# A change to a kernel

A Trainium2 kernel in raw Bass. Each change is traced through the code before it is run; then its result is given, and at the end why.

## The inputs

From the reference program:

~~~python
kernel_name = 'mk_gnn_preln_d4_gnn_r8_1a58f6'
~~~

The reference program's inputs, by name, type and shape:

~~~text
x: float32 [1250, 512]
src: int32 [40000]
dst: int32 [40000]
edge_attr_20: float32 [40000, 20]
edge_attr_4: float32 [40000, 4]
edge_type_32: int32 [40000]
edge_weight: float32 [40000]
edge_weight1: float32 [40000, 1]
L0_gnn_bases: float32 [8, 512, 512]
L0_gnn_w_comp: float32 [32, 8]
L0_gnn_h_bias: float32 [512]
L1_gnn_W1: float32 [512, 512]
L1_gnn_b1: float32 [512]
L1_gnn_W2: float32 [512, 512]
L1_gnn_b2: float32 [512]
L2_gnn_w_in2f_s: float32 [128, 32]
L2_gnn_w_in2f_v: float32 [128, 32]
L2_gnn_W1: float32 [20, 32]
L2_gnn_b1: float32 [32]
L2_gnn_W2: float32 [32, 192]
L2_gnn_b2: float32 [192]
L2_gnn_w_f2o1_s: float32 [64, 128]
L2_gnn_w_f2o1_v: float32 [64, 128]
L2_gnn_w_f2o2_s: float32 [128, 128]
L2_gnn_w_f2o2_v: float32 [128, 128]
L3_gnn_label: int32 [1]
L3_gnn_W1_l: float32 [512, 512]
L3_gnn_W1_r: float32 [512, 512]
L3_gnn_b1: float32 [512]
L3_gnn_W2_l: float32 [512, 512]
L3_gnn_W2_r: float32 [512, 512]
L3_gnn_b2: float32 [512]
~~~

## The kernel

This version passes the check below. Parts that the changes do not touch are left out, as marked.

~~~python
import concourse.bass as bass
from concourse import mybir
from contextlib import ExitStack
P = 128
NODES, FEAT, EDGES = 1250, 512, 40000
BLOCKS = -(-NODES // P)
LAST = NODES - (BLOCKS - 1) * P
HALF = BLOCKS // 2
KIN = FEAT // P
CHUNKS = 320
REAL_CHUNKS = -(-EDGES // P)
TAIL = EDGES - (REAL_CHUNKS - 1) * P
BASES, RELS = 8, 32
WIN = 12
WINDOWS = -(-NODES // WIN)
DSTP = WINDOWS * WIN + 4
AWIN = WIN * BLOCKS
HOTW = max(P, AWIN)
SPREAD = BASES * WIN
FULL_QUADS = REAL_CHUNKS // 4
REST = REAL_CHUNKS - 4 * FULL_QUADS
RING = 8
# ... lines 23 to 28 stand in the diff
SLOTS = RADIALS * QUAD * QUAD * P
ROW = 32
ZROW = 128
FILLS = 21
YCOL, RCUT, DSTC, SRCC = 20, 24, 25, 26
# ... lines 34 to 63 left out
def graph_layers(nc, src, dst, dst_next, etype, norm, attr, x, bases, w_comp, h_bias, g_w1, g_b1, g_w2, g_b2,
                 m_ws, m_wv, m_w1, m_b1, m_w2, m_b2, m_os, m_ov, m_qs, m_qv,
                 s_w1l, s_w1r, s_b1, s_w2l, s_w2r, s_b2, out):
# ... lines 67 to 75 left out
    with ctx:
        def sb(scope, name, shape, dt):
            return scope.enter_context(nc.sbuf_tensor(name, shape, dt))
        def sem(name):
            return ctx.enter_context(nc.semaphore(name))
# ... lines 81 to 85 left out
        src_i = sb(ctx, "src_i", [P, CHUNKS], i32)
# ... lines 87 to 95 left out
        idx_s = sb(ctx, "idx_s", [P, 2, QUAD * QUAD], i32)
# ... lines 97 to 108 left out
        turn = sb(ctx, "turn", [P, 2], f32)
# ... lines 110 to 114 left out
        coef = sb(coef_scope, "coef", [P, CHUNKS, BASES], f32)
# ... lines 116 to 118 left out
        idx = sb(part, "idx", [P, 2, 2 * RING], i32)
        hit = sb(part, "hit", [P, 2, QUAD, WIN], f32)
# ... lines 121 to 127 left out
        spread = sb(shared, "spread", [P, 2, QUAD, BASES, WIN], f32)
# ... lines 129 to 133 left out
        wc_blk = sb(part, "wc_blk", [P, QUAD * BASES], f32)
        wc_part = sb(part, "wc_part", [P, 3, QUAD * BASES], bf16)
# ... lines 136 to 153 left out
        att = sb(part, "att", [P, 2, QUAD, ROW], f32)
        part.close()
        z_scope.close()
# ... lines 157 to 162 stand in the diff
        x_low = [z[:, 2, 0:KIN, m * P:(m + 1) * P] for m in range(HALF)]
        x_add = [z[:, 1, 0:KIN, m * P:(m + 1) * P] for m in range(HALF)]
# ... lines 165 to 186 left out
        py = sb(late, "py", [P, 2, QUAD, 2 * HID], f32)
# ... lines 188 to 195 left out
        wa = sb(late, "wa", [P, KIN, FEAT], f32)
        seg_i = sb(late, "seg_i", [1, PLACES], i32)
        wb = sb(late, "wb", [P, KIN, FEAT], f32)
# ... lines 199 to 205 left out
        at = sb(late, "at", [P, 2, QUAD, QUAD, ROW], f32)
# ... lines 207 to 231 left out
        ps_all = ctx.enter_context(nc.psum_tensor("ps", [P, 8, 512], f32))
        ps = [ps_all[:, i, :] for i in range(8)]
        acc = ps_all[:, 3:8, :].rearrange("p i n -> p (i n)")
        def semaphores(names):
            return [sem(n) for n in names.split()]
        ld_tab, ld_wc, ld_bias, st_h, st_zero, ld_w12, st_u, ld_mp, ld_mq, ld_x1 = semaphores(
            "ld_tab ld_wc ld_bias st_h st_zero ld_w12 st_u ld_mp ld_mq ld_x1")
        ld_x = semaphores("ld_xp0 ld_xp1 ld_xp2 ld_xp3 ld_xp4")
        ld_et, ld_norm, row_ok, sel_ok, et_ok, et_pe, wc_ok, wc_up, wc_low = semaphores(
# ... lines 241 to 247 stand in the diff
        u_in = [sem(f"u_in{i}") for i in range(RING)]
        const, zero_ok, cnt_in, hit_ok, g_o, ga_o, z_zero, z_zero_a, et_hot, win_out, win_pe, cnt_pe, coef_pe, coef_ok, fit_ok = semaphores(
            "const zero_ok cnt_in hit_ok g_o ga_o z_zero z_zero_a et_hot win_out win_pe cnt_pe coef_pe coef_ok fit_ok")
# ... lines 251 to 261 stand in the diff
            "adj_act adj_ok deg_pe deg_ok deg_sq dis_ok bias_ok low_ok")
        h_row, tr_pe, ht_ok, lin_pe, hi_ok, agg_pe, pr_pe, out_ok = semaphores(
            "h_row tr_pe ht_ok lin_pe hi_ok agg_pe pr_pe out_ok")
        u_pe, u_ev, t_pe, t_act, h_pe, h_act, h_ok, w_pe, y_ok, p_ok, v_ok, m_ok, m_pe, agg_ok, pre_ok = semaphores(
            "u_pe u_ev t_pe t_act h_pe h_act h_ok w_pe y_ok p_ok v_ok m_ok m_pe agg_ok pre_ok")
# ... lines 267 to 273 stand in the diff
        def ht_of(q):
            return q if q < BLOCKS else q + TURNED
        OCT = 2 * QUAD
        OCTS = REAL_CHUNKS // OCT
# ... lines 278 to 280 left out
        TILES = BASES * KIN
# ... lines 282 to 284 left out
        assert JOINS[1] + TILES == EARLY and LOWER == EARLY + TILES and REAL_CHUNKS == OCTS * OCT + 1
# ... lines 286 to 292 left out
        def counted(i):
            return max(0, min(REAL_CHUNKS, (i + 1 - COUNT_FROM) * REAL_CHUNKS // COUNTED))
# ... lines 295 to 297 left out
            return len([1 for t, n in ORDERED if t <= s]) - EARLY_N - 1
        LOW_OCT, LOW_APART = counted(tile_end(LOWER + 6)) // OCT + 1, 5
# ... lines 300 to 306 stand in the diff
            with eng.Fori(first, n - last) as i:
                body(i)
            for i in range(n - last, n):
                body(i)
# ... lines 311 to 323 left out
        def loaded(r, rpar):
# ... lines 325 to 329 left out
        def in_reg(eng, value):
            return value if isinstance(value, int) else eng.to_reg(value)
        def after(eng, s, value):
            if not isinstance(value, int) or value > 0:
                eng.wait_ge(s, value)
        block = ctx.enter_context(nc.Block())
        @block.sync
        def _(sp):
            sp.dma_start(dst_i[:, :], dst).then_inc(ld_tab, 16)
            sp.dma_start(src_i[:, :], src).then_inc(ld_tab, 16)
            sp.dma_start(next_i, dst_next).then_inc(ld_next, 16)
# ... lines 341 to 347 left out
            for q in range(QUAD):
                sp.dma_start(wc_blk[RELS * q:RELS * (q + 1), BASES * q:BASES * (q + 1)], w_comp).then_inc(ld_wc, 16)
# ... lines 350 to 353 left out
            for i in range(FILLS):
# ... lines 355 to 358 left out
                sp.dma_start(slots[i * SLOTS // FILLS:(i + 1) * SLOTS // FILLS, :].rearrange(
                                 "(p a r) c -> p a (r c)", p=P, r=ZROW // ROW),
# ... lines 361 to 377 stand in the diff
                sp.dma_start(w1_blk[HID * c:HID * c + RAD, h], m_w1).then_inc(ld_mp, 16)
                sp.dma_start(w2_blk[h, P * c:P * (c + 1)], m_w2).then_inc(ld_mp, 16)
                sp.dma_start(b1_c[h, :], m_b1).then_inc(ld_mp, 16)
            sp.dma_start(b2_f[:, 0, :], m_b2.to_broadcast([3, P])).then_inc(ld_mp, 16)
            def sorted_quad(qn, par):
# ... lines 383 to 386 left out
                sp.dma_start(at[:, par, :, :, :].rearrange("p s c w -> p (s c w)"),
                             slots[bass.ds(qn * QUAD * QUAD * P, QUAD * QUAD * P), :].rearrange(
# ... lines 389 to 392 left out
            sp.dma_start(os_t[0:2 * HID, :], m_os).then_inc(ld_mq, 16)
            for i in range(2):
                sp.dma_start(ov_t[2 * HID * i:2 * HID * (i + 1), :], m_ov).then_inc(ld_mq, 16)
            sp.dma_start(qs_t, m_qs).then_inc(ld_mq, 16)
            sp.dma_start(qv_t, m_qv).then_inc(ld_mq, 16)
            sp.wait_ge(out_ok, AGG[2])
            for t, w in ((wa, s_w1l), (wb, s_w1r)):
                sp.dma_start(t[:, :, :], w.rearrange("(k p) f -> p k f", p=P)).then_inc(ld_w3, 16)
            sp.dma_start(b_a[:, 0:KIN], s_b1).then_inc(ld_w3, 16)
            sp.dma_start(b_b[:, :], s_b2.to_broadcast([P, FEAT])).then_inc(ld_w3, 16)
            def sorted_pair(i):
                for par in range(2):
                    sorted_quad(2 * i + par, par)
# ... lines 406 to 414 stand in the diff
            for par in range(2):
                sp.wait_ge(st_o[par], 16 * BLOCKS // 2)
        @block.scalar
        def _(act):
# ... lines 419 to 426 left out
            def row_slot(q, n):
                after(act, tr_pe, q - RING_H + 1)
# ... lines 429 to 439 left out
            def spread_by_node(lap, banks):
                act.wait_ge(node_pe, lap + 1)
# ... lines 442 to 445 left out
            def turned(lap, to, function):
                for i in range(TURNED):
                    k, (a, b) = i % KIN, GROUPS[i // KIN]
                    act.wait_ge(out_ok, AGG[lap] + i + 1)
# ... lines 450 to 453 left out
            clear(zk[3][:, BLOCKS * FEAT:BASES * DSTP], BASES * DSTP - BLOCKS * FEAT)
            clear(zk[2][:, 0:BASES * DSTP // 2], BASES * DSTP // 2)
# ... lines 456 to 475 left out
            def take_block(m):
                if m < HALF - 1:
                    act.wait_ge(half_pe, m + 1)
# ... lines 479 to 482 left out
            def source_pair(p):
                if p >= PAIRS:
                    act.wait_ge(a_pe, 2 * (p - PAIRS) + 2)
# ... lines 486 to 500 left out
            act.wait_ge(edges_done, 1)
# ... lines 502 to 505 left out
            for t in range(EARLY + KIN, UPPER):
                base_tile(t)
                if t == JOINS[2] + TILES - 1 + KIN:
                    take_block(2)
                    for k in range(2):
                        act.dma_start(w1_t[k], g_w1[k * P:(k + 1) * P, :]).then_inc(ld_w1, 16)
# ... lines 512 to 518 left out
                if t == LOWER + KIN + 2:
                    m = BLOCKS - 1
                    act.dma_start(x_high[m - HALF][0:LAST, :], x[m * P:m * P + LAST, :]).then_inc(ld_xh, 16)
                    for k in range(2, KIN):
                        act.dma_start(w1_t[k], g_w1[k * P:(k + 1) * P, :]).then_inc(ld_w1, 16)
                while pairs <= REAL_CHUNKS // 2 and 2 * (pairs - PAIRS) + 2 <= counted(tile_end(t - KIN + 1) - 1):
                    source_pair(pairs)
                    pairs += 1
            assert pairs == REAL_CHUNKS // 2 + 1
# ... lines 528 to 533 left out
            for i in range(BLOCKS + 4):
# ... lines 535 to 547 left out
                if i >= 4:
                    n = UPPER_FIRST[i - 4]
                    if i == 4:
                        act.wait_ge(deg_ok, 1)
                        nc.scalar.activation(dis[:, :], deg[:, :], ACT.Sqrt, bias=1.0).then_inc(deg_sq, 1)
# ... lines 553 to 561 stand in the diff
            act.wait_ge(ld_w12, 48)
            turned(0, ht, ACT.Relu)
            for n in range(BLOCKS):
# ... lines 565 to 580 left out
            def radial(st, r, par, s8):
# ... lines 582 to 586 left out
                if more(r + 1) and s8 % QUAD == 3:
                    half = (s8 // QUAD + 1) % 2 * QUAD
                    act.wait_ge(near_pe, 2 * (r + 1) + 2)
                    after(act, m_ok, st - 3)
                    nc.scalar.activation(u[:, half:half + QUAD, 0, :], ps[2].rearrange("p (s f) -> p s f", f=P), ACT.Copy)\
                        .then_inc(near_ev, 1)
                if valid(st + 1):
# ... lines 594 to 596 left out
                    after(act, m_ok, st)
# ... lines 598 to 602 left out
                if more(r + 1) and s8 % QUAD == 0:
                    act.wait_ge(t_pe, r + 2)
                    after(act, h_pe, r + 1)
# ... lines 606 to 621 left out
            act.wait_ge(ld_mq, 16 * 5)
# ... lines 623 to 667 left out
            act.wait_ge(ld_w3, 64)
# ... lines 669 to 672 left out
        def _(pool):
# ... lines 674 to 694 left out
            def copy_indices(at_chunk, par):
                nc.gpsimd.tensor_copy(idx[:, par, :], src_i[:, bass.ds(at_chunk, 2 * RING)]).then_inc(idx_ok, 1)
            def gather_lap(i, par, first, chunks=2 * RING):
                at_chunk = i * 4 * RING + par * 2 * RING
                indexed = in_reg(pool, i * 2 + par + 1)
                for c in range(chunks):
                    used = in_reg(pool, at_chunk + c - RING + 1)
                    pool.wait_ge(fit_ok, 1)
                    if not first or c >= RING:
                        pool.wait_ge(z_pe, used)
                    if c == 0:
                        pool.wait_ge(idx_ok, indexed)
                    if c == RING and chunks == 2 * RING:
                        copy_indices(at_chunk + 2 * RING, 1 - par)
                    nc.gpsimd.indirect_dma_start(
                        out=gath[:, c % RING, :], out_offset=None, in_=h_rows,
                        in_offset=bass.IndirectOffsetOnAxis(ap=idx[:, par, c:c + 1], axis=0))\
                        .then_inc(gathered[c % RING], 16)
            def rest_of_program(skip):
                pool.wait_ge(rank_ok, 1)
                pool.wait_ge(st_zero, 16 * FILLS)
                def copy_slots(chunk, turn_of):
                    nc.gpsimd.tensor_copy(idx_s[:, turn_of, :], slot_i[:, bass.ds(chunk, QUAD * QUAD)]).then_inc(att_ok, 1)
                def scatter_lap(i, turn_of, chunks=2 * OCT):
                    copied = in_reg(pool, i + 1)
# ... lines 720 to 736 stand in the diff
                    for turn_of in range(2):
                        scatter_lap(i * 2 + turn_of, turn_of)
# ... lines 739 to 746 stand in the diff
                               allow_small_or_imprecise_dtypes=True)
                nc.gpsimd.memset(w1_blk[:, :], 0.0)
                nc.gpsimd.memset(w2_blk[:, :], 0.0).then_inc(cnt_zero, 1)
                pool.wait_ge(st_u, 16 * BLOCKS)
                def gather_dst(st, par, s8):
                    if not valid(st):
                        return
                    there, used = in_reg(pool, lap16(st, s8)), in_reg(pool, st - RING + 1)
                    pool.wait_ge(st_u, 16 * BLOCKS)
                    pool.wait_ge(ld_at[s8 // QUAD], there)
                    after(pool, m_ok, used)
                    if s8 % QUAD == 1 and not (isinstance(st, int) and st < QUAD):
                        last = (s8 - 2) % RING
                        pool.wait_ge(u_in[last], in_reg(pool, lap_u(st - 2, last, QUAD - skip)))
                        pool.sem_inc(at_free, 1)
                    at_i = at[:, s8 // QUAD, s8 % QUAD, :, :].bitcast(i32)
                    for c in range(skip, QUAD):
                        nc.gpsimd.indirect_dma_start(
                            out=u[:, s8, c + 1 - skip, :], out_offset=None, in_=u_rows,
                            in_offset=bass.IndirectOffsetOnAxis(ap=at_i[:, c, DSTC:DSTC + 1], axis=0))\
# ... lines 767 to 774 left out
            with pool.If(pool.value_load(fits[0:1, 0:1], min_val=0, max_val=1) == 1):
# ... lines 776 to 782 left out
                gather_lap(LAPS, 1, False, REAL_CHUNKS - LAPS * 4 * RING - 2 * RING)
                rest_of_program(1)
            with pool.Else():
# ... lines 786 to 799 stand in the diff
            mm = nc.tensor.matmul
            pe.wait_ge(const, 2)
# ... lines 802 to 814 left out
            for i in range(2 * SLICES):
# ... lines 816 to 822 left out
                for g in range(half * ETS // 2, (half + 1) * ETS // 2):
                    for w in range(3):
                        last = mm(ps[j % 3][:, g * QUAD * BASES:(g + 1) * QUAD * BASES],
# ... lines 826 to 832 left out
            def add_edges(bank, h_slot, s_of):
                for k in range(KIN):
                    last = mm(bank[:, k * SPREAD:(k + 1) * SPREAD], gath[:, h_slot, k * P:(k + 1) * P],
                              s_of.rearrange("p b d -> p (b d)"), start=True, stop=True)
                return last
            def edge_chunk(c):
                if c % QUAD == 0:
                    pe.wait_ge(spread_ok, c // QUAD + 1)
                pe.wait_ge(gathered[c % RING], 16 * (c // RING) + 16)
                if c >= QUAD:
                    pe.wait_ge(z_add, c - QUAD + 2)
                add_edges(ps[c % QUAD], c % RING, spread[:, c // QUAD % 2, c % QUAD, :, :]).then_inc(z_pe, 1)
# ... lines 845 to 854 left out
            def base_product(i, in_order):
# ... lines 856 to 858 left out
                if t == JOINS[n]:
                    if in_order and n < HALF - 2:
                        pe.wait_ge(z_add, DONE_BY[n] + 1)
                    elif in_order and n == 3:
                        pe.wait_ge(z_add, REAL_CHUNKS)
                    elif not in_order or n >= HALF:
                        pe.wait_ge(edges_done, 1)
# ... lines 866 to 870 left out
                elif t == JOINS[n] + TILES - 1:
                    last.then_inc(half_pe, 1)
            with pe.If(fit == 1):
                for c in range(REAL_CHUNKS):
# ... lines 875 to 880 left out
                for i in range(due(REAL_CHUNKS - 1), EARLY_N):
                    base_product(i, True)
# ... lines 883 to 891 stand in the diff
                    pe.wait_ge(h_row, q + 1)
                    after(pe, ht_ok, ht_of(q) - 1)
# ... lines 894 to 898 left out
                def product(p, turned, n, w, ht=ht):
                    r = rows(n)
                    pe.wait_ge(ht_ok, turned)
                    after(pe, split_ok, p - 1)
                    for k in range(KIN):
                        last = mm(ps[6 + p % 2][0:r, :], ht[:, k, n * P:n * P + r], w[k], start=(k == 0), stop=(k == KIN - 1))
                    last.then_inc(lin_pe, 1)
                def aggregate(lap, n, bank, order=range(BLOCKS)):
                    r = rows(n)
                    for i, s in enumerate(order):
                        if n == 0:
                            if lap == 0:
                                pe.wait_ge(adj_ok, i + 1)
                            pe.wait_ge(split_ok, lap * BLOCKS + (UPPER_FIRST.index(s) if lap == 0 else i) + 1)
# ... lines 913 to 916 left out
                def aggregate_turned(lap, i, bank, order=range(BLOCKS)):
                    k, (a, b) = i % KIN, GROUPS[i // KIN]
                    for j, s in enumerate(order):
                        if i == 0:
                            if lap == 0:
                                pe.wait_ge(adj_ok, j + 1)
                            pe.wait_ge(split_ok, lap * BLOCKS + (UPPER_FIRST.index(s) if lap == 0 else j) + 1)
# ... lines 924 to 927 left out
                def by_node_rows(column, banks):
                    for n in range(BLOCKS):
                        r, a = rows(n), n % 4 * P
                        last = mm(ps[banks[n // 4]][:, a:a + r], column[0:r, n:n + 1].broadcast_to([r, P]), ident[0:r, 0:r],
                                  start=True, stop=True)
                    last.then_inc(node_pe, 1)
                def group_done(layer, n):
                    return HT[layer] + KIN * ([n * P < b for a, b in GROUPS].index(True) + 1)
                def weight(t):
                    return [t[:, k, :] for k in range(KIN)]
                for i in range(BLOCKS + 1):
# ... lines 939 to 942 left out
                    if i == 1:
                        pe.wait_ge(ld_w1, 16 * KIN)
                    if i == 2:
                        pe.wait_ge(deg_ok, 1)
                    if i:
                        product(i - 1, i, UPPER_FIRST[i - 1], w1_t)
# ... lines 949 to 952 left out
                for i in range(TURNED):
                    if i == 1:
                        pe.wait_ge(node_ok, 1)
                    after(pe, out_ok, i - 3)
# ... lines 957 to 963 stand in the diff
                    if n == 0:
                        pe.wait_ge(split_ok, 2 * BLOCKS)
                    after(pe, u_ev, n - 1)
# ... lines 967 to 970 left out
                for n in range(BLOCKS + 2):
                    if n < BLOCKS:
                        after(pe, out_ok, AGG[1] + n - 3)
                        aggregate(1, n, ps[(3 + TURNED + n) % 4])
                    if n == 2:
                        pe.wait_ge(ld_mu, 32)
# ... lines 977 to 984 left out
                def message(st, r, par, s8):
                    if more(r + 1) and s8 % QUAD == 2:
                        pe.wait_ge(y_ok, r + 2)
                        pe.wait_ge(act_o, 3 * (r + 1) + 1)
                        for q in range(QUAD):
                            last = mm(ps[2][:, q * P:(q + 1) * P], dst_b[:, q, :].broadcast_to([P, P]), ident_b[:, :],
# ... lines 991 to 999 left out
                    if valid(st + 1):
                        rn, rpar = (r + (s8 + 1) // QUAD - s8 // QUAD, (s8 + 1) // QUAD % 2)
                        pe.wait_ge(h_ok, rn + 1)
                        after(pe, m_ok, st)
                        q = (s8 + 1) % QUAD
                        mm(ps[1 - par][:, :], ones_b[:, :], b2_r[:, :].unsqueeze(1).broadcast_to([P, QUAD, P]),
# ... lines 1006 to 1008 left out
                    if more(r + 1) and s8 % QUAD == 0:
                        rpar = (s8 // QUAD + 1) % 2
                        pe.wait_ge(ld_at[rpar], loaded(r + 1, rpar))
# ... lines 1012 to 1043 left out
                pe.wait_ge(ld_mq, 16 * 5)
                pe.wait_ge(agg_ok, HALF)
                pe.wait_ge(q_x, 1)
                for n in range(-2, BLOCKS + 3):
                    if n + 2 < BLOCKS:
                        m = n + 2
                        r = rows(m)
                        after(pe, q_ev, m)
# ... lines 1052 to 1055 left out
                    if 0 <= n + 1 < BLOCKS:
# ... lines 1057 to 1059 left out
                        after(pe, q_act, m)
# ... lines 1061 to 1066 left out
                    if 0 <= n < BLOCKS:
                        r = rows(n)
                        pe.wait_ge(q_ok, n + 1)
                        after(pe, q_x, n + 1)
# ... lines 1071 to 1077 left out
                    if n == 3:
                        pe.wait_ge(ld_w3, 64)
                    if 0 <= n - 3 < BLOCKS:
                        product(2 * BLOCKS + n - 3, HT[3] + n - 2, n - 3, weight(wa))
# ... lines 1082 to 1084 left out
                for i in range(TURNED):
# ... lines 1086 to 1088 left out
                    after(pe, out_ok, AGG[2] + i - 1)
                    aggregate_turned(2, i, ps[i % 2])
                    for c in range(KIN):
# ... lines 1092 to 1101 stand in the diff
                    aggregate(3, n, ps[n % 2])
                    for k in range(KIN):
                        last = mm(ps[2 + n % 2][0:r, :], ht2[:, k, n * P:n * P + r], wb[:, k, :],
                                  start=(k == 0), stop=(k == KIN - 1))
                    last.then_inc(pr_pe, 1)
            def count(t):
                pe.wait_ge(hot_ok, t + 1)
# ... lines 1109 to 1112 left out
                if t >= 2:
                    pe.wait_ge(a_add, t)
                mm(ps[5 + t % 2 * 2][:, 0:AWIN], hot_s[:, t // 2 % PAIRS, t % 2, :], hot_d[:, t % QUAD, 0:AWIN], start=True, stop=True)\
                    .then_inc(a_pe, 1)
            def degrees():
                pe.wait_ge(cnt_done, 4)
# ... lines 1119 to 1123 left out
            def base_products(in_order, between):
# ... lines 1125 to 1127 left out
                for j in LAST_ORDER:
# ... lines 1129 to 1134 left out
                    last.then_inc(half_pe, 1)
# ... lines 1136 to 1141 left out
            with pe.Else():
                pe.sem_inc(a_pe, REAL_CHUNKS)
                for k in range(BLOCKS):
                    rank(k)
                for i in range(EARLY_N):
# ... lines 1147 to 1153 stand in the diff
        @block.vector
        def _(dve):
            v = nc.vector
# ... lines 1157 to 1193 left out
            v.tensor_scalar(win_f, dst_i[0:1, :], 0.0, float(DSTP - WIN), ALU.max, ALU.min).then_inc(win_out, 1)
            v.tensor_scalar(win_i[0:1, :], dst_i[0:1, :], 0.0, float(DSTP - WIN), ALU.max, ALU.min)
            v.tensor_scalar(tmp_i, src_i[:, :], P - 1, None, ALU.bitwise_and).then_inc(dve_o, n_v.up())
# ... lines 1197 to 1199 left out
            v.tensor_scalar(tmp_i, src_i[:, :], 7, None, ALU.logical_shift_right).then_inc(dve_o, n_v.up())
# ... lines 1201 to 1209 left out
            dve.wait_ge(ld_next, 16)
# ... lines 1211 to 1292 left out
            def make_spread(g, par):
                dve.wait_ge(hit_ok, g + 1)
                v.tensor_tensor(spread[:, par, :, :, :],
                                hit[:, par, :, :].unsqueeze(2).broadcast_to([P, QUAD, BASES, WIN]),
                                coef[:, bass.ds(g * QUAD, QUAD), :].unsqueeze(3).broadcast_to([P, QUAD, BASES, WIN]),
                                ALU.mult).then_inc(spread_ok, 1)
            def add_chunk(t, bank, w):
                dve.wait_ge(z_pe, t + 1)
                dve.wait_ge(z_add, t + 1)
                zw = z[:, :, :, bass.ds(w, WIN)]
                v.tensor_tensor(zw, zw, bank[:, 0:KIN * SPREAD].rearrange("p (k b d) -> p k b d", k=KIN, b=BASES), ALU.add)\
                    .then_inc(z_add, 1)
            def add_quad(g, par, further, chunks=QUAD, beside_chunk=None):
                w = load4(win_i[0:1, bass.ds(g * QUAD, QUAD)], DSTP - WIN)
                for q in range(chunks):
                    if q == 3 and further:
                        dve.wait_ge(z_pe, g * QUAD + QUAD)
# ... lines 1310 to 1316 left out
            def rank_begin(i):
                if i == 0:
                    v.memset(start_k[:, 0:1], -float(OFFSET))
                    v.tensor_scalar(blk_i, src_i[:, :], 7, None, ALU.logical_shift_right).then_inc(dve_o, n_v.up())
# ... lines 1321 to 1416 left out
            with dve.If(fit == 1):
                v.memset(turn[:, 0:1], 0.0).then_inc(z_add, 1)
# ... lines 1419 to 1426 left out
                add_quad(FULL_QUADS - 1, 1, False)
                add_quad(FULL_QUADS, 0, False, REST)
# ... lines 1429 to 1435 stand in the diff
                        dve.wait_ge(g_o, c * (1 + 2 * WINDOWS) + k * 2 + 1)
                        v.tensor_scalar(hit[:, 0, 0, :], iota_w[:, 0:WIN], one_off[:, 0:1], None, ALU.is_equal).then_inc(g_o, 1)
                        dve.wait_ge(g_o, c * (1 + 2 * WINDOWS) + k * 2 + 2)
                        v.tensor_scalar(one_off[:, 0:1], one_off[:, 0:1], -float(WIN), None, ALU.add).then_inc(g_o, 1)
# ... lines 1440 to 1452 stand in the diff
            v.memset(cnt_f[:, CLEARED:], 0.0).then_inc(dve_o, n_v.up())
            def make_hot(t, slot):
                v.tensor_scalar(hot_d[:, slot, 0:AWIN], iota_a[:, 0:AWIN], acol[:, bass.ds(t, 1)], None, ALU.is_equal)\
                    .then_inc(hot_ok, 1)
            def count_oct(g, further=OCT, chunks=OCT):
                w = load4(win_i[0:1, bass.ds(g * OCT, OCT)], DSTP - WIN)
                for q in range(chunks):
                    t = g * OCT + q
                    dve.wait_ge(a_pe, t + 1)
                    dve.wait_ge(a_add, t + 1)
                    cw = cnt[:, :, bass.ds(w[q], WIN)]
                    v.tensor_tensor(cw, cw, ps[5 + q % 2 * 2][:, 0:AWIN].rearrange("p (d s) -> p s d", s=BLOCKS), ALU.add)\
                        .then_inc(a_add, 1)
                    if q < further:
                        make_hot(t + QUAD, q % QUAD)
                    low, apart = divmod(t - LOW_OCT * OCT, LOW_APART)
# ... lines 1469 to 1484 left out
            def sum_blocks():
                dve.wait_ge(tile_pe, UPPER - KIN)
                v.tensor_tensor(cnt_sum[:, :, :], cnt[:, 0:HALF, 0:NODES], cnt[:, HALF:BLOCKS, 0:NODES], ALU.add).then_inc(cnt_done, 1)
                dve.wait_ge(cnt_done, 1)
                v.tensor_tensor(cnt_sum[:, 0:2, :], cnt_sum[:, 0:2, :], cnt_sum[:, 2:4, :], ALU.add).then_inc(cnt_done, 1)
                dve.wait_ge(cnt_done, 2)
                v.tensor_tensor(cnt_sum[:, 0, :], cnt_sum[:, 0, :], cnt_sum[:, 1, :], ALU.add).then_inc(cnt_done, 1)
                dve.wait_ge(cnt_done, 3)
                for i, (a, b) in enumerate(((0, HALF * P), (HALF * P, NODES))):
                    last = v.tensor_tensor(deg_part[i], cnt_sum[:, 0, a:b], cnt_sum[:, 4, a:b], ALU.add)
                last.then_inc(cnt_done, 1)
            shared_waits = n_v.n
            def layers(graph, near):
                n_v.n = shared_waits
                def lower_part(p, n, scale=None):
# ... lines 1500 to 1502 left out
                    if scale is None:
                        v.tensor_tensor(hl[0:r, n, :], bank, up, ALU.subtract).then_inc(split_ok, 1)
                    else:
                        v.scalar_tensor_tensor(hl[0:r, n, :], bank, scale, up, ALU.mult, ALU.subtract).then_inc(split_ok, 1)
# ... lines 1507 to 1519 left out
                def taken(n):
                    r = rows(n)
                    if n >= HALF:
                        dve.wait_ge(half_pe, HALF + UPPER_FIRST.index(n))
# ... lines 1524 to 1559 left out
                dve.wait_ge(ld_w12, 48)
# ... lines 1561 to 1671 left out
                def message(st, r, par, s8):
# ... lines 1673 to 1680 left out
                    if more(r + 1) and s8 % QUAD == 0:
                        dve.wait_ge(ld_at[rpar], loaded(r + 1, rpar))
# ... lines 1683 to 1696 left out
                dve.wait_ge(ld_mq, 16 * 5)
# ... lines 1698 to 1724 left out
                dve.wait_ge(ld_w3, 64)
                add_bias(3 * BLOCKS)
                dve.wait_ge(node_ok, 2)
                for i in range(TURNED):
                    a, b = GROUPS[i // KIN]
                    dve.wait_ge(agg_pe, AGG[2] + i + 1)
                    after(dve, ht_ok, HT[4] + i - 1 if i >= 2 else 0)
# ... lines 1732 to 1740 left out
                for n in range(BLOCKS):
                    r = rows(n)
                    dve.wait_ge(agg_pe, AGG[3] + n + 1)
                    after(dve, st_o[n % 2], 16 * (n // 2))
# ... lines 1745 to 1750 left out
            with dve.If(fit == 1):
# ... lines 1752 to 1756 left out
                v.memset(turn[:, 1:2], 0.0).then_inc(a_add, 1)
# ... lines 1758 to 1761 left out
                dve.wait_ge(a_add, REAL_CHUNKS + 1)
                sum_blocks()
                layers(adj, True)
            with dve.Else():
# ... lines 1766 to 1772 stand in the diff
                    v.tensor_scalar(one_off[:, 1:2], dst_i[:, bass.ds(c, 1)], float(BLOCKS), None, ALU.mult)\
                        .then_inc(ga_o, 1)
                    dve.wait_ge(ga_o, c * (2 + WINDOWS) + 1)
                    v.tensor_tensor(one_off[:, 0:1], one_off[:, 1:2], sized_i[:, 0:1], ALU.add).then_inc(ga_o, 1)
# ... lines 1777 to 1790 stand in the diff
                sum_blocks()
                layers(adj_any, False)
def kernel(x, src, dst, edge_attr_20, edge_attr_4, edge_type_32, edge_weight, edge_weight1, L0_gnn_bases, L0_gnn_w_comp,
# ... lines 1794 to 1806 left out
    words = [np.asarray(edge_attr_20), np.asarray(edge_attr_4), np.asarray(edge_weight).reshape(EDGES, 1),
             np.asarray(dst, np.int32).reshape(EDGES, 1).view(f32), np.asarray(src, np.int32).reshape(EDGES, 1).view(f32),
             np.zeros((EDGES, ROW - SRCC - 1), f32)]
    arrays = dict(
        src=by_chunks(src)[:, :, 0], dst=by_chunks(dst, PADDST)[:, :, 0], etype=etype,
        dst_next=by_chunks(np.append(np.asarray(dst)[1:], np.asarray(dst)[-1:]), PADDST)[:, :, 0],
        norm=by_chunks(edge_weight1)[:, :, 0], attr=by_chunks(np.concatenate(words, axis=1)), x=x,
        bases=L0_gnn_bases, w_comp=L0_gnn_w_comp, h_bias=np.asarray(L0_gnn_h_bias).reshape(1, FEAT),
        g_w1=L1_gnn_W1, g_b1=np.asarray(L1_gnn_b1).reshape(KIN, P).T, g_w2=L1_gnn_W2,
# ... lines 1816 to 1821 left out
        s_w2l=np.asarray(L3_gnn_W2_l).T, s_w2r=np.asarray(L3_gnn_W2_r).T, s_b2=np.asarray(L3_gnn_b2).reshape(1, FEAT))
# ... lines 1823 to 1832 left out
~~~

## The check

Each version is built for the chip and then run in the instruction-level simulator with its race detector on. The run must end, and the outputs must be finite and agree with the reference within bounds. A version can fail by a data race, a semaphore race, a deadlock, NaN or inf, wrong values, a read of memory that it has not written, or a refusal by the build. The simulator fills memory that was never written with NaN and refuses most reads of bytes that still belong to an earlier tile. The race detector takes semaphore waits and drains, with what follows from them, as order. Queue order serves between TensorE's matmuls and transposes, except in the row-tile case below; on another engine it does not order a compute instruction's write after an earlier compute instruction's read, whatever the distance. It also counts as data races, when nothing orders them, two engines on one PSUM bank and 32-partition quadrant, reads included; two matmuls from different row tiles of one tiling mode into one bank and quadrant; and two Pool instructions in which different Q7 cores both read or both write the same 16 partitions, the cores being counted from each operand's start partition. A wait on an engine's compute instruction covers its earlier compute instructions. Most reads of SBUF or PSUM bytes last written under another tensor's name are refused, padding included.

## Change 1, to the kernel above

~~~diff
--- before.py
+++ after.py
@@ -23,6 +23,7 @@
 QUAD = 4
 PAIRS = 3
 LAPS = REAL_CHUNKS // (4 * RING)
+ATTS = 4
 STEPS = 81
 PLACES = STEPS * QUAD
 RADIALS = -(-STEPS // QUAD)
@@ -157,6 +158,7 @@
         cnt_f = cnt[:, :, :].rearrange("p s d -> p (s d)").bitcast(f32)
         sort_t = base_t[:, :, :].rearrange("p k f -> p (k f)")
         zero_t = att[:, 0, :, :].rearrange("p c w -> p (c w)")
+        att_of = [att[:, 0, :, :], att[:, 1, :, :]] + [z[:, 3, b, 0:QUAD * ROW].rearrange("p (c w) -> p c w", c=QUAD) for b in (6, 7)]
         src_neg = src_i[:, :].bitcast(f32)
         run_sum, place, blk_f, slot_f, blk_i, in_blk = (sort_t[:, CHUNKS * i:CHUNKS * (i + 1)] for i in range(6))
         blk_i, in_blk = blk_i.bitcast(i32), in_blk[:, 0:CHUNKS // 2].bitcast(bf16)
@@ -241,7 +243,7 @@
             "ld_et ld_norm row_ok sel_ok et_ok et_pe wc_ok wc_up wc_low")
         ld_base = semaphores("ld_base0 ld_base1 ld_base2 ld_base3")
         ld_xl, ld_xz, ld_xh, st_x = semaphores("ld_xl ld_xz ld_xh st_x")
-        ld_att, st_att = semaphores("ld_att0 ld_att1"), semaphores("st_att0 st_att1")
+        ld_att, st_att = semaphores("ld_att0 ld_att1 ld_att2 ld_att3"), semaphores("st_att0 st_att1 st_att2 st_att3")
         ld_at = semaphores("ld_at0 ld_at1")
         st_o = semaphores("st_o0 st_o1")
         gathered = [sem(f"gathered{i}") for i in range(RING)]
@@ -251,11 +253,10 @@
         src_ok, hot_abs, hot_src = semaphores("src_ok hot_abs hot_src")
         ln_stat, ln_std, ln_rs, ln_h = semaphores("ln_stat ln_std ln_rs ln_h")
         idx_ok, spread_ok, z_pe, z_add = semaphores("idx_ok spread_ok z_pe z_add")
-        g_idx, g_gath, g_spread, g_pe, g_add, edges_done = semaphores(
-            "g_idx g_gath g_spread g_pe g_add edges_done")
+        edges_done = sem("edges_done")
         in_ok, rank_pe, rank_ok, cnt_zero = semaphores("in_ok rank_pe rank_ok cnt_zero")
-        hot_ok, a_pe, a_add, ga_hot, ga_pe, ga_add, cnt_done = semaphores(
-            "hot_ok a_pe a_add ga_hot ga_pe ga_add cnt_done")
+        hot_ok, a_pe, a_add, ga_pe, cnt_done = semaphores(
+            "hot_ok a_pe a_add ga_pe cnt_done")
         tile_pe, half_pe, o_free, o_done, att_ok = semaphores(
             "tile_pe half_pe o_free o_done att_ok")
         adj_act, adj_ok, deg_pe, deg_ok, deg_sq, dis_ok, bias_ok, low_ok = semaphores(
@@ -267,7 +268,7 @@
         q_t, q_ev, q_o, q_act, q_ok, q_pe, q_x = semaphores("q_t q_ev q_o q_act q_ok q_pe q_x")
         dve_o, act_o = semaphores("dve_o act_o")
         at_free, near_pe, near_ev, node_pe, node_ok = semaphores("at_free near_pe near_ev node_pe node_ok")
-        ld_w1, ld_mu, ld_w3, ld_w4, ld_w5, ld_next, split_ok = semaphores("ld_w1 ld_mu ld_w3 ld_w4 ld_w5 ld_next split_ok")
+        ld_w1, ld_mu, ld_w3, ld_next, split_ok = semaphores("ld_w1 ld_mu ld_w3 ld_next split_ok")
         TURN = (5, 4)
         HT = [0, BLOCKS, BLOCKS + TURNED, 2 * BLOCKS + TURNED, 3 * BLOCKS + TURNED, 3 * BLOCKS + 2 * TURNED]
         AGG = [0, TURNED, TURNED + BLOCKS, 2 * TURNED + BLOCKS, 2 * TURNED + 2 * BLOCKS]
@@ -300,7 +301,7 @@
         assert LOW_OCT * OCT + 3 * HALF * LOW_APART < REAL_CHUNKS - 2 * OCT
         assert all(due(DONE_BY[n]) <= ORDERED.index((JOINS[n], n)) for n in range(HALF - 2))
         REAL_QUADS = -(-REAL_CHUNKS // QUAD)
-        ATT_DONE = [16 * len([t for t in range(REAL_CHUNKS) if t // QUAD % 2 == par]) for par in range(2)]
+        ATT_DONE = [16 * len([t for t in range(REAL_CHUNKS) if t // QUAD % ATTS == slot]) for slot in range(ATTS)]
         def steps(eng, n, first, last, body, skip=0):
             for i in range(skip, first):
                 body(i)
@@ -361,17 +362,19 @@
                              zero_t.unsqueeze(1).broadcast_to([P, SLOTS * ROW // P // FILLS // ZROW, ZROW]))\
                     .then_inc(st_zero, 16)
             sp.wait_ge(st_zero, 16 * FILLS)
-            def attributes(g, par, lap):
-                after(sp, st_att[par], 16 * QUAD * lap)
-                sp.dma_start(att[:, par, :, :], attr[:, bass.ds(g * QUAD, QUAD), :]).then_inc(ld_att[par], 16)
-            def attribute_pair(i):
-                for par in range(2):
-                    attributes(2 * i + par, par, i)
-            steps(sp, REAL_QUADS // 2, 1, 0, attribute_pair)
-            attributes(REAL_QUADS - 1, (REAL_QUADS - 1) % 2, REAL_QUADS // 2)
+            sp.wait_ge(half_pe, 1)
+            def attributes(g, slot, lap):
+                after(sp, st_att[slot], 16 * QUAD * lap)
+                sp.dma_start(att_of[slot], attr[:, bass.ds(g * QUAD, QUAD), :]).then_inc(ld_att[slot], 16)
+            def attribute_lap(i):
+                for slot in range(ATTS):
+                    attributes(ATTS * i + slot, slot, i)
+            steps(sp, REAL_QUADS // ATTS, 1, 0, attribute_lap)
+            for g in range(REAL_QUADS // ATTS * ATTS, REAL_QUADS):
+                attributes(g, g % ATTS, g // ATTS)
             sp.wait_ge(adj_ok, BLOCKS)
-            for par in range(2):
-                sp.wait_ge(st_att[par], ATT_DONE[par])
+            for slot in range(ATTS):
+                sp.wait_ge(st_att[slot], ATT_DONE[slot])
             sp.wait_ge(cnt_zero, 2)
             for c in range(QUAD):
                 h = slice(HID * c, HID * (c + 1))
@@ -406,9 +409,9 @@
             steps(sp, RADIALS // 2, 1, 0, sorted_pair, skip=1)
             sorted_quad(RADIALS - 1, 0)
             sp.wait_ge(lin_pe, 3 * BLOCKS)
-            sp.dma_start(wa[:, :, :], s_w2l.rearrange("(k p) f -> p k f", p=P)).then_inc(ld_w4, 16)
+            sp.dma_start(wa[:, :, :], s_w2l.rearrange("(k p) f -> p k f", p=P)).then_inc(ld_w3, 16)
             sp.wait_ge(pr_pe, TURNED)
-            sp.dma_start(wb[:, :, :], s_w2r.rearrange("(k p) f -> p k f", p=P)).then_inc(ld_w5, 16)
+            sp.dma_start(wb[:, :, :], s_w2r.rearrange("(k p) f -> p k f", p=P)).then_inc(ld_mq, 16)
             for n in range(BLOCKS):
                 sp.wait_ge(out_ok, AGG[3] + n + 1)
                 sp.dma_start(out[n * P:n * P + rows(n), :], low[0:rows(n), n % 2, :]).then_inc(st_o[n % 2], 16)
@@ -553,9 +556,9 @@
                         act.wait_ge(dis_ok, 1)
                     upper_part(i - 4, n, dis[0:rows(n), n:n + 1])
                     if i == 4:
-                        act.dma_start(wb[:, :, :], g_w2.rearrange("(k p) f -> p k f", p=P)).then_inc(ld_w12, 16)
                         act.dma_start(b_a[:, 0:KIN], g_b1).then_inc(ld_w12, 16)
                         act.dma_start(b_b[:, :], g_b2.to_broadcast([P, FEAT])).then_inc(ld_w12, 16)
+            act.dma_start(wa[:, :, :], g_w2.rearrange("(k p) f -> p k f", p=P)).then_inc(ld_w12, 16)
             act.wait_ge(adj_ok, BLOCKS)
             act.dma_start(ws_t[:, :], m_ws).then_inc(ld_mu, 16)
             act.dma_start(wv_t[:, :], m_wv).then_inc(ld_mu, 16)
@@ -720,17 +723,17 @@
                     pool.wait_ge(st_zero, 16 * FILLS)
                     pool.wait_ge(att_ok, copied)
                     for c in range(chunks):
-                        par, r = c // QUAD % 2, P if chunks == 2 * OCT or c < chunks - 1 else TAIL
+                        slot, r = c // QUAD, P if chunks == 2 * OCT or c < chunks - 1 else TAIL
                         if c % QUAD == 0:
-                            loaded = in_reg(pool, i * 32 + c // OCT * 16 + 16)
+                            loaded = in_reg(pool, i * 16 + 16)
                             pool.wait_ge(rank_ok, 1)
-                            pool.wait_ge(ld_att[par], loaded)
-                        if c == OCT and chunks == 2 * OCT:
+                            pool.wait_ge(ld_att[slot], loaded)
+                        if c == (ATTS - 1) * QUAD and chunks == 2 * OCT:
                             copy_slots((i + 1) * 2 * OCT, 1 - turn_of)
                         nc.gpsimd.indirect_dma_start(
                             out=slots, out_offset=bass.IndirectOffsetOnAxis(
                                 ap=idx_s[0:r, turn_of, c:c + 1], axis=0),
-                            in_=att[0:r, par, c % QUAD, :], in_offset=None).then_inc(st_att[par], 16)
+                            in_=att_of[slot][0:r, c % QUAD, :], in_offset=None).then_inc(st_att[slot], 16)
                 laps = REAL_CHUNKS // (2 * OCT)
                 copy_slots(0, 0)
                 with pool.Fori(0, laps // 2) as i:
@@ -739,8 +742,8 @@
                 scatter_lap(laps - 1, 0)
                 scatter_lap(laps, 1, REAL_CHUNKS - laps * 2 * OCT)
                 pool.wait_ge(adj_ok, BLOCKS)
-                for par in range(2):
-                    pool.wait_ge(st_att[par], ATT_DONE[par])
+                for slot in range(ATTS):
+                    pool.wait_ge(st_att[slot], ATT_DONE[slot])
                 nc.gpsimd.iota(row_neg[:, :], pattern=[[0, 1]], base=0, channel_multiplier=-1,
                                allow_small_or_imprecise_dtypes=True)
                 nc.gpsimd.iota(iota_h[:, :], pattern=[[1, P]], base=0, channel_multiplier=0,
@@ -786,14 +789,14 @@
                 with pool.Fori(0, REAL_CHUNKS) as c:
                     used = in_reg(pool, c * WINDOWS + 1)
                     pool.wait_ge(fit_ok, 1)
-                    pool.wait_ge(g_add, used)
-                    nc.gpsimd.tensor_copy(idx[:, 0, 0:1], src_i[:, bass.ds(c, 1)]).then_inc(g_idx, 1)
+                    pool.wait_ge(z_add, used)
+                    nc.gpsimd.tensor_copy(idx[:, 0, 0:1], src_i[:, bass.ds(c, 1)]).then_inc(idx_ok, 1)
                     indexed = in_reg(pool, c + 1)
                     pool.wait_ge(fit_ok, 1)
-                    pool.wait_ge(g_idx, indexed)
+                    pool.wait_ge(idx_ok, indexed)
                     nc.gpsimd.indirect_dma_start(
                         out=gath[:, 0, :], out_offset=None, in_=h_rows,
-                        in_offset=bass.IndirectOffsetOnAxis(ap=idx[:, 0, 0:1], axis=0)).then_inc(g_gath, 16)
+                        in_offset=bass.IndirectOffsetOnAxis(ap=idx[:, 0, 0:1], axis=0)).then_inc(gathered[0], 16)
                 rest_of_program(0)
         @block.tensor
         def _(pe):
@@ -883,9 +886,9 @@
             with pe.Else():
                 with pe.Fori(0, REAL_CHUNKS) as c:
                     with pe.Fori(0, WINDOWS) as k:
-                        pe.wait_ge(g_gath, c * 16 + 16)
-                        pe.wait_ge(g_spread, c * WINDOWS + k + 1)
-                        add_edges(ps[0], 0, spread[:, 0, 0, :, :]).then_inc(g_pe, 1)
+                        pe.wait_ge(gathered[0], c * 16 + 16)
+                        pe.wait_ge(spread_ok, c * WINDOWS + k + 1)
+                        add_edges(ps[0], 0, spread[:, 0, 0, :, :]).then_inc(z_pe, 1)
             def layers(upper, lower, graph, near):
                 def transpose_rows(q, n, vectors=False):
                     r = rows(n)
@@ -957,7 +960,7 @@
                     aggregate_turned(0, i, ps[(3 + i) % 4], ADJ_ORDER)
                 pe.wait_ge(ld_w12, 48)
                 for n in range(BLOCKS):
-                    product(BLOCKS + n, group_done(1, n), n, weight(wb))
+                    product(BLOCKS + n, group_done(1, n), n, weight(wa))
                 def u_product(n):
                     r = rows(n)
                     pe.wait_ge(ht_ok, HT[2] + n + 1)
@@ -1092,10 +1095,10 @@
                         last = mm(ps[2 + i % 2][:, 0:b - a], wb[:, c, k * P:(k + 1) * P], ht[:, c, a:b],
                                   start=(c == 0), stop=(c == KIN - 1))
                     last.then_inc(pr_pe, 1)
-                pe.wait_ge(ld_w4, 16)
+                pe.wait_ge(ld_w3, 16 * 5)
                 for n in range(BLOCKS):
                     product(3 * BLOCKS + n, group_done(4, n), n, weight(wa), ht2)
-                pe.wait_ge(ld_w5, 16)
+                pe.wait_ge(ld_mq, 16 * 6)
                 for n in range(BLOCKS):
                     r = rows(n)
                     after(pe, out_ok, AGG[3] + n - 1)
@@ -1147,7 +1150,7 @@
                     base_product(i, False)
                 with pe.Fori(0, REAL_CHUNKS) as c:
                     with pe.Fori(0, WINDOWS) as k:
-                        pe.wait_ge(ga_hot, c * WINDOWS + k + 1)
+                        pe.wait_ge(hot_ok, c * WINDOWS + k + 1)
                         mm(ps[5][:, 0:AWIN], hot_d[:, 1, 0:P], hot_d[:, 0, 0:AWIN], start=True, stop=True).then_inc(ga_pe, 1)
                 base_products(False, lambda i: None)
                 layers(hs[:, :, :].bitcast(f32), hl[:, :, :].bitcast(f32), adj_any, False)
@@ -1429,7 +1432,7 @@
                 dve.wait_ge(z_add, REAL_CHUNKS + 1)
                 v.memset(one_off[:, 1:2], 0.0).then_inc(edges_done, 1)
             with dve.Else():
-                v.memset(turn[:, 0:1], 0.0).then_inc(g_add, 1)
+                v.memset(turn[:, 0:1], 0.0).then_inc(z_add, 1)
                 with dve.Fori(0, REAL_CHUNKS) as c:
                     v.tensor_scalar(one_off[:, 0:1], dst_i[:, bass.ds(c, 1)], 0.0, None, ALU.add).then_inc(g_o, 1)
                     with dve.Fori(0, WINDOWS) as k:
@@ -1440,13 +1443,13 @@
                         v.tensor_tensor(spread[:, 0, 0, :, :],
                                         hit[:, 0, 0, :].unsqueeze(1).broadcast_to([P, BASES, WIN]),
                                         coef[:, bass.ds(c, 1), :].rearrange("p t b -> p (t b)").unsqueeze(2)
-                                        .broadcast_to([P, BASES, WIN]), ALU.mult).then_inc(g_spread, 1)
-                        dve.wait_ge(g_pe, c * WINDOWS + k + 1)
-                        dve.wait_ge(g_add, c * WINDOWS + k + 1)
+                                        .broadcast_to([P, BASES, WIN]), ALU.mult).then_inc(spread_ok, 1)
+                        dve.wait_ge(z_pe, c * WINDOWS + k + 1)
+                        dve.wait_ge(z_add, c * WINDOWS + k + 1)
                         zw = z[:, :, :, bass.ds(k * WIN, WIN)]
                         v.tensor_tensor(zw, zw, ps[0][:, 0:KIN * SPREAD].rearrange("p (k b d) -> p k b d", k=KIN, b=BASES), ALU.add)\
-                            .then_inc(g_add, 1)
-                dve.wait_ge(g_add, REAL_CHUNKS * WINDOWS + 1)
+                            .then_inc(z_add, 1)
+                dve.wait_ge(z_add, REAL_CHUNKS * WINDOWS + 1)
                 v.memset(one_off[:, 1:2], 0.0).then_inc(edges_done, 1)
                 n_v.n = at_edges
                 all_ranks()
@@ -1766,7 +1769,7 @@
                 dve.sem_inc(src_ok, 1)
                 dve.wait_ge(cnt_zero, 1)
                 dve.wait_ge(dve_o, shared_waits)
-                v.memset(turn[:, 1:2], 0.0).then_inc(ga_add, 1)
+                v.memset(turn[:, 1:2], 0.0).then_inc(a_add, 1)
                 with dve.Fori(0, REAL_CHUNKS) as c:
                     v.tensor_scalar(hot_d[:, 1, 0:P], iota_a[:, 0:P], srclo[:, bass.ds(c, 1)], None, ALU.is_equal)
                     v.tensor_scalar(sized_i[:, 0:1], src_i[:, bass.ds(c, 1)], 7, None, ALU.logical_shift_right)
@@ -1777,14 +1780,14 @@
                     with dve.Fori(0, WINDOWS) as k:
                         dve.wait_ge(ga_o, c * (2 + WINDOWS) + k + 2)
                         v.tensor_scalar(hot_d[:, 0, 0:AWIN], iota_a[:, 0:AWIN], one_off[:, 0:1], None, ALU.is_equal)\
-                            .then_inc(ga_hot, 1)
+                            .then_inc(hot_ok, 1)
                         dve.wait_ge(ga_pe, c * WINDOWS + k + 1)
                         v.tensor_scalar(one_off[:, 0:1], one_off[:, 0:1], -float(AWIN), None, ALU.add).then_inc(ga_o, 1)
-                        dve.wait_ge(ga_add, c * WINDOWS + k + 1)
+                        dve.wait_ge(a_add, c * WINDOWS + k + 1)
                         cw = cnt[:, :, bass.ds(k * WIN, WIN)]
                         v.tensor_tensor(cw, cw, ps[5][:, 0:AWIN].rearrange("p (d s) -> p s d", s=BLOCKS), ALU.add)\
-                            .then_inc(ga_add, 1)
-                dve.wait_ge(ga_add, REAL_CHUNKS * WINDOWS + 1)
+                            .then_inc(a_add, 1)
+                dve.wait_ge(a_add, REAL_CHUNKS * WINDOWS + 1)
                 for m in range(HALF):
                     for step in range(3):
                         take_low(m, step)
~~~

### Trace

1. Hunks in order.
 - `ATTS = 4`; `att_of` adds two attribute slots at `z[:, 3, 6, 0:128]` and `z[:, 3, 7, 0:128]`.
 - `ld_att` and `st_att` grow to four; `g_idx g_gath g_spread g_pe g_add ga_hot ga_add ld_w4 ld_w5` go.
 - `ATT_DONE` is per slot; SP waits `half_pe` 1, then loads attributes in laps of four quads.
 - The last weight loads count on `ld_w3` and `ld_mq`.
 - `g_w2` goes to `wa`, after ACT's loop.
 - Pool scatters from `att_of[slot]`; `copy_slots` moves from chunk 8 to chunk 12.
 - The Else arms of Pool, PE and DVE use `idx_ok`, `gathered[0]`, `spread_ok`, `z_pe`, `z_add`, `hot_ok`, `a_add`.
 - PE reads `weight(wa)` in lap 1 and waits `ld_w3` 80 and `ld_mq` 96.

2. Shapes. QUAD*ROW = 128 floats, so `z[:, 3, b, 0:128]` is [128, 128] and becomes [128, 4, 32], the shape of `att[:, par]` and of the source `attr[:, ds, :]`. `att_of[slot][0:r, c % QUAD, :]` is [r, 32]. Dim 0 remains the partition, and an SBUF slice is a legal DMA source or destination.

3. When are the `z` bytes free? Block 0's columns are exactly 0:128. A block joins at `JOINS[n]` and stays for TILES = 8*4 = 32 tiles, one per (base, k); `elif t == JOINS[n] + TILES - 1: last.then_inc(half_pe, 1)` closes block 0. ACT's `act.wait_ge(half_pe, m + 1)` agrees that count 1 means block 0. The Trainium skill's TensorE page has matmuls complete in program order, so the increment covers block 0's earlier reads. SP's `sp.wait_ge(half_pe, 1)` precedes the first write.

4. Could DVE still add into columns 0:128 after that? Block 0 starts only after `pe.wait_ge(z_add, DONE_BY[n] + 1)`, and its result would already be wrong if a later chunk touched it. DVE's adds to these columns therefore reach SP through `z_add`, PE and `half_pe`. `x_low` and `x_add` lie in k = 2 and k = 1, so they do not meet k = 3. `x_high` and `w1_t` are defined in left-out lines.

5. Does the new `half_pe` wait make a cycle? Block 0 needs gathers, edges and base tiles. In the fit arm Pool finishes `gather_lap` before `rest_of_program`, and no printed line of that path waits for attributes or scatters. SP has issued its earlier loads by then. What follows on SP is attributes, then `adj_ok`. No cycle is visible.

6. SP's counts. REAL_CHUNKS = 313, REAL_QUADS = 79, laps 79 // 4 = 19. Lap 0 loads quads 0..3 with no wait. Lap 1 waits 64 on each `st_att`, which is the four scatters of lap 0. Lap 18 loads 72..75 after 1152. The tail loads 76, 77, 78 into slots 0, 1, 2 after 64*19 = 1216. Loads per slot: 20, 20, 20, 19, ending at 320, 320, 320, 304.

7. Pool's counts. 313 // 16 = 19 laps: the loop runs 0..17, then 18, then lap 19 with 9 chunks, c = 0..8, on slots 0, 0, 0, 0, 1, 1, 1, 1, 2. Lap 0 waits 16, lap 18 waits 304, lap 19 waits 320 on slots 0..2 only. These match step 6. Scatters per slot: 80, 80, 77, 76; `ATT_DONE` gives 1280, 1280, 1232, 1216, the same. No wait exceeds its supply, and each load waits for the whole previous use of its slot.

8. Does `copy_slots` at c = 12 overwrite indices still being read? In lap i it writes `idx_s[:, 1 - turn_of]`, read by lap i-1's 16 scatters. Just before, Pool passed `ld_att[3]` at 16*i + 16, having passed slots 0..2 at c = 0, 4, 8. Each of those loads waited `st_att[slot]` 64*i, the completion of lap i-1's scatters on that slot. All 16 are therefore complete. At c = 8 slot 3 would not have been covered, so the move matches the deeper ring.

9. Next lap's indices: `copy_slots(0, 0)` gives `att_ok` 1, lap i's copy gives i + 2, and lap i+1 waits i + 2. The last copy starts at column 304 and ends at 320 = CHUNKS. In bounds.

10. `ld_w12` still receives three DMAs, 48. PE, ACT and DVE wait 48. ACT issues the `wa` load before its own wait, and its loop up to i = 13 needs lap-0 products and splits. DVE's wait stands after left-out lines 1524 to 1559; whether lap 0's lower parts all precede it is not printed, though PE's own 48 wait stands after all ten lap-0 products.

11. Lifetime of `wa`. PE reads it in lap 1; the next write is `s_w1l` after `sp.wait_ge(out_ok, AGG[2])`, and AGG[2] counts all lap-1 aggregates, which consume every lap-1 product. At i = 13 ACT has dealt with product 9, so `w1_t` reads are behind it if `wa` lies there. The bytes under `wa` at that time cannot be listed from the printed allocations.

12. Why leave `wb`? Slot offsets in `z` are 4*(30336 + 7584) = 151680 and 156736, 512 bytes each. `wa`, `seg_i`, `wb` are 8192, 1296 and 8192 bytes, so a `wb` covering both slots would leave `wa` ending before them. `wb` is now first written by SP after `ATT_DONE`, which would order such an overlay. Offsets of `late` itself are not printed, so this is consistency, not proof.

13. `ld_w3`: four DMAs give 64, the fifth 80. The fifth follows `lin_pe` 3*BLOCKS, whose last products PE issues after its own wait for 64. The first four are thus complete before a fifth increment exists, and no partial sum can satisfy 64. `ld_mq`: os, two ov, qs, qv make 80. The sixth follows `pr_pe` TURNED, after PE passed 80. PE's 96 needs all six.

14. Else arms. `z_add` starts at 1 and reaches 313*105 + 1; Pool waits c*105 + 1, DVE c*105 + k + 1, as `g_add` did. `z_pe`, `spread_ok`, `hot_ok`, `a_add`, `idx_ok` and `gathered[0]` replace one for one, and their other printed increments are inside the fit arm or its helpers. `pe.sem_inc(a_pe, REAL_CHUNKS)` touches a semaphore that the Else loop does not use. Nine semaphores go and four come, so the supply does not tighten.

15. Weighing. Counts, index reuse and shared load semaphores all close. The riskiest access is the attribute DMA into `z[:, 3, 6:8, 0:128]`, closed against base products by `sp.wait_ge(half_pe, 1)`. What is left is a possible overlay, by an unseen `late` tensor, of these slots or of the earlier-filled `wa`; that would be a data race. No printed line shows one, so the forecast is a pass.

Verdict before the run: it passes the check (chance of passing: 72 in 100).

### Result

The version passed the check. It also gave the right result on a Trainium2 chip.

## Why change 1 passed

A near version failed with a data race:

~~~text
RaceCondition: Single-core race (core 0)
WRITE(idx_s) without proper synchronization with prior op READ(idx_s) that updates st_att3 to 16, but this WRITE only waited on st_att3 >= 0.
Prior Instruction I-2878 :  PL DMACopy out=[dt.float32@slots_set:[[32, 43008], [1, 32]]] in=[dt.float32@z_set+39184:[[40448, 128], [1, 32]], dt.int32@idx_s_set+12:[[32, 128], [1, 1]], R[Pool_last_index_2876]] queue=qPoolDynamic mode=Copy oob_is_err=True cce_op=AluOpType.bypass single_packet=False ant_dge_precooked=False  update:S[st_att3]+=16
[cut]
~~~

From that version to this one:

~~~diff
--- before.py
+++ after.py
@@ -729,5 +729,5 @@
                             pool.wait_ge(rank_ok, 1)
                             pool.wait_ge(ld_att[slot], loaded)
-                        if c == OCT and chunks == 2 * OCT:
+                        if c == (ATTS - 1) * QUAD and chunks == 2 * OCT:
                             copy_slots((i + 1) * 2 * OCT, 1 - turn_of)
                         nc.gpsimd.indirect_dma_start(
~~~

The easiest place to break is the index buffer `idx_s`. In lap i, `copy_slots((i + 1) * 2 * OCT, 1 - turn_of)` overwrites the half that lap i-1's 16 scatters read. Those scatters are DMAs, so by the check's rule issue order on Pool does not put the write after their reads; only a completion wait or an explicit drain on Pool does.

In this version the copy stands at `c == (ATTS - 1) * QUAD`, which is 12, after `pool.wait_ge(ld_att[slot], loaded)` for slots 0, 1, 2 and 3. Each of those loads waited for lap i-1's four scatters through `after(sp, st_att[slot], 16 * QUAD * lap)`. In lap 1, `ld_att[3]` at 32 implies `st_att[3]` at 64.

The near version copied at `c == OCT`, which is 8, after slots 0 to 2 only. Its message names the missing slot: the read at `idx_s_set+12` is chunk 12 of turn 0, its source `z_set+39184` is 3*10112 + 7*1264, the slot on base 7, and the write "only waited on st_att3 >= 0". The scatter took `st_att3` to 16, so it belongs to lap 0, and the write is likely lap 1's copy into turn 0.

The trace in hindsight. The forecast was right. Step 8 decided it, and its "At c = 8 slot 3 would not have been covered" is exactly the near version's race.

Step 4 has a false word: "Block 0 starts only after `pe.wait_ge(z_add, DONE_BY[n] + 1)`". That holds with `in_order`; the Else arm calls `base_product(i, False)`, which takes `pe.wait_ge(edges_done, 1)`. The order holds there too.

The other counts recompute: 1280, 1280, 1232, 1216; 313*105 + 1; nine semaphores out, four in.

Steps 3, 10, 11 and 12 rested partly on left-out lines. The pass shows no race on the overlays of `wa` and the two `z` slots on the path that ran; which arm ran is not printed.

To carry over. When a ring of buffers deepens, recheck every other buffer whose reuse was protected only through that ring's waits: here the index copy moved behind the wait on the last slot, because of the four loads only that slot's shows its earlier scatters complete.
